# A change to a kernel

A Trainium2 kernel in raw Bass. Each change is traced through the code before it is run; then its result is given, and at the end why.

## The inputs

From the reference program:

~~~python
kernel_name = 'mk_gnn_ffn_d1_gnn_r8_7a94a8'
_drawn_inputs = setup_inputs
def setup_inputs(seed: int=0):
    np.random.seed(seed)
    _w = jnp.asarray
    def _rec_inputs():
        import jax
        import jax.numpy as jnp
        _gk = jax.random.key(seed)
        x = -0.0003713 + 1 * jax.random.normal(jax.random.fold_in(_gk, 1), (6250, 256), jnp.float32)
        src = jax.random.randint(jax.random.fold_in(_gk, 2), (100000,), 0, 6250, jnp.int32)
        dst = jnp.minimum((6250 * jax.random.uniform(jax.random.fold_in(_gk, 3), (100000,)) ** 2.0).astype(jnp.int32), 49999)
        _o = jnp.argsort(dst, stable=True)
        src = src[_o]
        dst = dst[_o]
        return (x, src, dst)
    x, src, dst = _rec_inputs()
    def _L0_gnn_setup():
        import jax, jax.numpy as jnp
        import numpy as np
        N, E, D_IN, D_OUT = (6250, 200000, 256, 256)
        key = jax.random.key(seed)
        k1, k2, k3, k4, k5, k6 = jax.random.split(key, 6)
        x = jax.random.normal(k1, (N, D_IN), dtype=jnp.float32)
        edge_index = jax.random.randint(k2, (2, E), 0, N, dtype=jnp.int64)
        s = 1.0 / np.sqrt(D_IN)
        W1 = jax.random.uniform(k3, (D_OUT, D_IN), minval=-s, maxval=s, dtype=jnp.float32)
        b1 = jax.random.uniform(k4, (D_OUT,), minval=-s, maxval=s, dtype=jnp.float32)
        W2 = jax.random.uniform(k5, (D_OUT, D_IN), minval=-s, maxval=s, dtype=jnp.float32)
        b2 = jax.random.uniform(k6, (D_OUT,), minval=-s, maxval=s, dtype=jnp.float32)
        return {'x': x, 'W1': W1, 'b1': b1, 'W2': W2, 'b2': b2, 'edge_index': edge_index}
    _L0_gnn_all = _L0_gnn_setup()
    _L0_gnn_in = {k: v for k, v in _L0_gnn_all.items() if k in ('W1', 'b1', 'W2', 'b2')}
    del _L0_gnn_all
    def _L0_ffn_setup():
        import jax, jax.numpy as jnp
        import numpy as np
        B, S, D, H, E, K = (8, 1024, 256, 1024, 8, 2)
        key = jax.random.key(seed)
        ks = jax.random.split(key, 7)
        s_in = 1.0 / np.sqrt(D)
        s_hid = 1.0 / np.sqrt(H)
        return {'x': jax.random.normal(ks[0], (B, S, D), dtype=jnp.float32), 'Wg': jax.random.uniform(ks[1], (E, D), jnp.float32, -s_in, s_in), 'bg': jax.random.uniform(ks[2], (E,), jnp.float32, -s_in, s_in), 'W1': jax.random.uniform(ks[3], (E, H, D), jnp.float32, -s_in, s_in), 'b1': jax.random.uniform(ks[4], (E, H), jnp.float32, -s_in, s_in), 'W2': jax.random.uniform(ks[5], (E, D, H), jnp.float32, -s_hid, s_hid), 'b2': jax.random.uniform(ks[6], (E, D), jnp.float32, -s_hid, s_hid)}
    _L0_ffn_all = _L0_ffn_setup()
    _L0_ffn_in = {k: v for k, v in _L0_ffn_all.items() if k in ('Wg', 'bg', 'W1', 'b1', 'W2', 'b2')}
    del _L0_ffn_all
    return {'x': x, 'src': src, 'dst': dst, 'L0_gnn_W1': _L0_gnn_in['W1'], 'L0_gnn_b1': _L0_gnn_in['b1'], 'L0_gnn_W2': _L0_gnn_in['W2'], 'L0_gnn_b2': _L0_gnn_in['b2'], 'L0_ffn_Wg': _L0_ffn_in['Wg'], 'L0_ffn_bg': _L0_ffn_in['bg'], 'L0_ffn_W1': _L0_ffn_in['W1'], 'L0_ffn_b1': _L0_ffn_in['b1'], 'L0_ffn_W2': _L0_ffn_in['W2'], 'L0_ffn_b2': _L0_ffn_in['b2']}
def setup_inputs(seed=0):
    import zlib
    import numpy as np
    out = dict(_drawn_inputs(seed))
    spreads = {}
    factors = {'L0_ffn_b1': 6.405, 'L0_ffn_b2': 5.036}
    for name, (base, spread) in spreads.items():
        noise = np.random.default_rng([zlib.crc32(name.encode()), seed]).standard_normal(out[name].shape)
        drawn = base * np.exp(spread * noise) if base else spread * noise
        out[name] = jnp.asarray(drawn.astype(out[name].dtype))
    for name, factor in factors.items():
        out[name] = (out[name] * factor).astype(out[name].dtype)
    return out
~~~

## The kernel

This version passes the check below. Parts that the changes do not touch are left out, as marked.

~~~python
from contextlib import ExitStack
import concourse.bass as bass
from concourse import mybir
ALU = mybir.AluOpType
ACT = mybir.ActivationFunctionType
AX = mybir.AxisListType
F32 = mybir.dt.float32
F16 = mybir.dt.float16
I32 = mybir.dt.int32
U16 = mybir.dt.uint16
ENG = mybir.EngineType
P = 128
N = 6250
D = 256
DK = D // P
H = 1024
HB = H // P
E = 8
K = 2
EDGES = 100000
NT = -(-N // P)
TAIL = N - (NT - 1) * P
U = 7
NB = NT // U
NP = NT * P
W = D + 1
EPS = 1e-5
EP = 125
EC = EDGES // EP
COLS = [144, 328, 328]
def most_blocks(n, buckets, size):
    return (n + buckets * (size - 1)) // size
R = 16
CH = [-(-most_blocks(EP * c, NT, P) // R) * R for c in COLS]
CH0 = [sum(CH[:g]) for g in range(len(CH))]
NCH = sum(CH)
CMAX, CHMAX = max(COLS), max(CH)
PU = 8
LOOK = 2
NPS = 4
T = 256
TT = T // P
TILES = most_blocks(K * N, E, T)
TILES += TILES % 2
SLOTS = TILES * T
SC = SLOTS // P
RU = 14
RING = [4] * len(COLS) + [2]
class Count:
    def __init__(self):
        self.at = 0
        self.k = 0
    def enter(self, i, per):
        self.before, self.per = self.at + self.k, per
        self.at, self.k = self.before + i * per, 0
    def leave(self, trips):
        assert self.k == self.per
        self.at, self.k = self.before + trips * self.per, 0
    def value(self):
        return self.at + self.k
    def up(self):
        self.k += 1
        return self.value()
def gnn_moe(nc, x, src, dst, gw1t, gw2t, gb1, gb2, wgt, bg, w1, b1, w2, b2, out):
    ytab = nc.dram_tensor("ytab", [NP, D], F32, kind="Internal").ap()
    xtab = nc.dram_tensor("xtab", [NP, D], F32, kind="Internal").ap()
    ztab = nc.dram_tensor("ztab", [K * N + SLOTS, D], F32, kind="Internal").ap()
    with ExitStack() as ctx:
        def sb(name, shape, dt=F32):
            return ctx.enter_context(nc.sbuf_tensor(name, shape, dt))
        def sem(name):
            return ctx.enter_context(nc.semaphore(name))
        bank = [ctx.enter_context(nc.psum_tensor(f"bank{i}", [P, 512], F32)) for i in range(8)]
        ident = sb("ident", [P, P])
        ones = sb("ones", [P, P])
        before = sb("before", [P, P])
        iota = sb("iota", [P, P])
        iota_q = sb("iota_q", [P, P], F16)
        iota_c = sb("iota_c", [P, CHMAX], F16)
        zero16 = sb("zero16", [P, P], F16)
# ... lines 81 to 99 left out
        rowidx = sb("rowidx", [P, NCH], I32)
        local = sb("local", [P, NCH + LOOK])
        offs = sb("offs", [1, NCH], I32)
        stage = sb("stage", [P, R], I32)
        onehot = sb("onehot", [P, NPS, P])
        tot = sb("tot", [P, NT])
# ... lines 106 to 108 left out
        base = sb("base", [P, NT])
        ge = sb("ge", [P, CHMAX])
        ohq = sb("ohq", [P, 4, P], F16)
        ohc = sb("ohc", [P, 4, CHMAX], F16)
        val = sb("val", [P, 4, 2, P], F16)
# ... lines 114 to 122 left out
        def take(n, dt=F32):
            a = room[0]
            room[0] += n
            assert room[0] <= 10752
            v = arena[:, a:a + n]
            return v if dt is F32 else v.bitcast(dt)
        rows = take(R * W).rearrange("p (r w) -> p r w", w=W)
        src_i, dst_i = take(EC, I32), take(EC, I32)
        blk16 = take(EC // 2, F16)
        val1, val2 = take(EC), take(EC)
        pos, pos_c, pos_q = take(CMAX), take(CMAX), take(CMAX)
        tmp_i = take(EC, I32)
        inb = take(U * CMAX // 2, U16).rearrange("p (u c) -> p u c", u=U)
# ... lines 136 to 139 left out
        sel = [take(NT * E).rearrange("p (t e) -> p t e", e=E) for _ in range(3)]
        cum = take(E * NT).rearrange("p (e t) -> p e t", t=NT)
# ... lines 142 to 146 left out
        tok_c, tok_q, tok_v1, tok_v2 = (take(NT * K) for _ in range(4))
# ... lines 148 to 160 left out
        G = range(len(COLS))
        s_const, s_tail0, s_x, s_edge, s_w = (sem(n) for n in ("consts", "tail_zeroed", "x_in", "edges_in", "weights_in"))
# ... lines 163 to 169 left out
        s_qc = [sem(f"onehots{g}") for g in G] + [sem("onehots_e")]
        s_val = [sem(f"scaled{g}") for g in G] + [sem("scaled_e")]
        s_pl = [sem(f"placed{g}") for g in G] + [sem("placed_e")]
        s_tab = sem("tables_ready")
# ... lines 174 to 176 left out
        s_v = sem("vector_steps")
        s_stage, s_oh, s_agg, s_sum = sem("staged"), sem("onehot_ready"), sem("chunk_multiplied"), sem("chunk_summed")
        s_row = [sem(f"rows_in{r}") for r in range(R)]
# ... lines 180 to 183 left out
        s_pass = sem("passed")
# ... lines 185 to 193 left out
        block = ctx.enter_context(nc.Block())
# ... lines 195 to 257 left out
        def _(pool):
# ... lines 259 to 274 left out
            pool.memset(agg[:, :], 0.0).then_inc(s_const, 1)
            pool.memset(rows[:, :, D:W], 1.0).then_inc(s_const, 1)
            pool.memset(local[:, NCH:NCH + LOOK], 0.0).then_inc(s_const, 1)
            pool.wait_ge(s_w, 16 * 6)
# ... lines 279 to 285 left out
            def gathers(i, first):
                for r in range(R):
                    if r % (R // 2) == 0:
                        pool.wait_ge(s_stage, i * 2 + r // (R // 2) + 1)
                    if not first:
                        pool.wait_ge(s_agg, (i - 1) * R + r + 1)
                        pool.sem_inc(s_pass)
                    pool.indirect_dma_start(out=rows[:, r, 0:D], out_offset=None, in_=ytab[:, :],
                                            in_offset=bass.IndirectOffsetOnAxis(ap=stage[:, r:r + 1], axis=0)).then_inc(s_row[r], 16)
            gathers(0, True)
            with pool.Fori(1, NCH // R) as i:
                gathers(i, False)
# ... lines 298 to 323 left out
        def _(act):
# ... lines 325 to 327 left out
            def linear_out(i, first):
                for u in range(U + 1):
                    if u < U:
                        act.wait_ge(s_tr, i * U + u + 1)
                        act.activation(xnT[:, u, :], bank[u % 2][:, 0:D], ACT.Copy).then_inc(s_xT, 1)
                    if u > 0:
                        act.wait_ge(s_mm, i * U + u)
                        if u == 1 and not first:
                            act.wait_ge(s_yst, i * 16)
                        act.activation(yout[:, u - 1, :], bank[4 + (u - 1) % 2][:, 0:D], ACT.Copy).then_inc(s_y, 1)
# ... lines 338 to 340 left out
            def scaled(g, c, w, lanes, v1, v2):
                act.wait_ge(s_qc[g], 2 * c + 1)
                if w is not None:
                    act.wait_ge(s_pl[g], w)
                act.activation(val[0:lanes, w_slot[0], 0, :], ohq[0:lanes, w_slot[0], :], ACT.Copy, scale=v1)
                act.activation(val[0:lanes, w_slot[0], 1, :], ohq[0:lanes, w_slot[0], :], ACT.Copy, scale=v2).then_inc(s_val[g], 1)
            w_slot = [0]
            def scale_columns(g, lanes, trips, unroll, v1, v2, c0):
                for u in range(unroll):
                    w_slot[0] = u % RING[g]
                    scaled(g, u, None if u < RING[g] else u - RING[g] + 1, lanes, v1[0:lanes, c0 + u:c0 + u + 1], v2[0:lanes, c0 + u:c0 + u + 1])
                with act.Fori(1, trips) as i:
                    for u in range(unroll):
                        w_slot[0] = u % RING[g]
                        scaled(g, i * unroll + u, i * unroll + u - RING[g] + 1, lanes,
                               v1[0:lanes, bass.ds(i * unroll + u + c0, 1)], v2[0:lanes, bass.ds(i * unroll + u + c0, 1)])
            for g in G:
                scale_columns(g, EP, COLS[g] // PU, PU, val1, val2, sum(COLS[:g]))
            act.wait_ge(s_tab, len(COLS))
            def staging(i, first):
                for h in range(2):
                    if not first:
                        act.wait_ge(s_agg, (i - 1) * R + (h + 1) * (R // 2))
                    act.activation(stage[:, h * (R // 2):(h + 1) * (R // 2)], rowidx[:, bass.ds(i * R + h * (R // 2), R // 2)],
                                   ACT.Copy).then_inc(s_stage, 1)
            staging(0, True)
            with act.Fori(1, NCH // R) as i:
                staging(i, False)
# ... lines 369 to 376 left out
            scale_columns(len(COLS), P, NT * K // RU, RU, tok_v1, tok_v2, 0)
# ... lines 378 to 409 left out
        def _(pe):
# ... lines 411 to 419 left out
            def bucket_sums(g, lanes, nb):
                pe.wait_ge(s_tot[g], NB if g < len(CH) else 1)
                pe.matmul(bank[6][0:nb, 0:1], tot[0:lanes, 0:nb], ones[0:lanes, 0:1], start=True, stop=True).then_inc(s_nb[g], 1)
                pe.wait_ge(s_nch[g], 1)
                pe.matmul(bank[6][0:nb, 0:1], before[0:nb, 0:nb], nbuck[0:nb, 1:2], start=True, stop=True).then_inc(s_sc[g], 1)
                pe.wait_ge(s_dg[g], 1)
                pe.matmul(bank[6][0:lanes, 0:nb], before[0:lanes, 0:lanes], tot[0:lanes, 0:nb], start=True, stop=False)
                pe.matmul(bank[6][0:lanes, 0:nb], ones[0:nb, 0:lanes], diag[0:nb, 0:nb], start=False, stop=True)
                n = CH[g] if g < len(CH) else TILES
                pe.matmul(bank[7][0:1, 0:n], ones[0:nb, 0:1], ge[0:nb, 0:n], start=True, stop=True).then_inc(s_bs[g], 1)
            def place(g, lanes, trips, unroll, n):
                for v in range(2):
                    pe.matmul(bank[4 + v][:, 0:n], zero16[0:lanes, :], iota_c[0:lanes, 0:n], start=True, stop=False)
                with pe.Fori(0, trips) as i:
                    for u in range(unroll):
                        c = i * unroll + u
                        pe.wait_ge(s_qc[g], 2 * c + 2)
                        pe.wait_ge(s_val[g], c + 1)
                        for v in range(2):
                            mm = pe.matmul(bank[4 + v][:, 0:n], val[0:lanes, u % RING[g], v, :], ohc[0:lanes, u % RING[g], 0:n], start=False, stop=False)
                        mm.then_inc(s_pl[g], 1)
                for v in range(2):
                    mm = pe.matmul(bank[4 + v][:, 0:n], zero16[0:lanes, :], iota_c[0:lanes, 0:n], start=False, stop=True)
                mm.then_inc(s_pl[g], 1)
            bucket_sums(0, EP, NT)
            def linear(i):
# ... lines 446 to 464 left out
            for g in G:
                if g:
                    bucket_sums(g, EP, NT)
                place(g, EP, COLS[g] // PU, PU, CH[g])
            def multiply(i, first):
                for r in range(R):
                    n = i * R + r
                    pe.wait_ge(s_row[r], i * 16 + 16)
                    pe.wait_ge(s_oh, n + 1)
                    if not (first and r < NPS):
                        pe.wait_ge(s_sum, n - NPS + 1)
                    pe.matmul(bank[r % NPS][:, 0:W], onehot[:, r % NPS, :], rows[:, r, :], start=True, stop=True).then_inc(s_agg, 1)
            pe.wait_ge(s_add, NT)
            multiply(0, True)
            with pe.Fori(1, NCH // R) as i:
                multiply(i, False)
            pe.wait_ge(s_sum, NCH)
            def gates(i):
                for u in range(U + 1):
                    if u < U:
                        transposes(i, u, s_xn2, s_tr2, s_xT2)
                    if u > 0:
                        m = u - 1
                        pe.wait_ge(s_xT2, i * U + m + 1)
                        if m == 0 and not isinstance(i, int):
                            pe.wait_ge(s_gadd, i)
                        for k in range(DK):
                            mm = pe.matmul(bank[2][:, m * E:(m + 1) * E], xnT[:, m, k * P:(k + 1) * P], gate_w[:, k, :],
                                           start=(k == 0), stop=(k == DK - 1))
                        mm.then_inc(s_gate, 1)
# ... lines 495 to 498 left out
            place(len(COLS), P, NT * K // RU, RU, SC)
# ... lines 500 to 548 left out
        def _(v):
            n = Count()
            def step(ins):
                ins.then_inc(s_v, 1)
                v.wait_ge(s_v, n.up())
# ... lines 554 to 563 left out
            def bucket_starts(g, lanes, nb, size, shift):
                v.wait_ge(s_nb[g], 1)
                step(v.tensor_scalar(nbuck_i[0:nb, 0:1], bank[6][0:nb, 0:1], float(size - 1), None, ALU.add))
                step(v.tensor_scalar(nbuck_i[0:nb, 1:2], nbuck_i[0:nb, 0:1], shift, None, ALU.logical_shift_right))
                v.tensor_copy(nbuck[0:nb, 1:2], nbuck_i[0:nb, 1:2]).then_inc(s_nch[g], 1)
                v.wait_ge(s_sc[g], 1)
                step(v.tensor_copy(nbuck[0:nb, 2:3], bank[6][0:nb, 0:1]))
                v.tensor_scalar(diag[0:nb, 0:nb], ident[0:nb, 0:nb], nbuck[0:nb, 2:3], float(size), ALU.mult, ALU.mult)
                m = CH[g] if g < len(CH) else TILES
                v.tensor_scalar(ge[0:nb, 0:m], iota_c[0:nb, 0:m], nbuck[0:nb, 2:3], None, ALU.is_ge).then_inc(s_dg[g], 1)
                v.wait_ge(s_bs[g], 1)
                step(v.tensor_scalar(base[0:lanes, 0:nb], bank[6][0:lanes, 0:nb], -1.0, None, ALU.add))
            def ranks(g):
                c0, C = sum(COLS[:g]), COLS[g]
                b16 = blk16[0:EP, c0:c0 + C]
                with v.Fori(0, NB) as i:
                    for u in range(U):
                        ins = v.tensor_scalar(inb[0:EP, u, 0:C], b16, iota[0:EP, bass.ds(i * U + u, 1)], None, ALU.is_equal, ALU.add,
                                              accum_out=tot[0:EP, bass.ds(i * U + u, 1)])
                    ins.then_inc(s_tot[g], 1)
                    v.wait_ge(s_tot[g], i + 1)
                bucket_starts(g, EP, NT, P, 7)
                step(v.memset(zeros[:, :], 0.0))
                step(v.tensor_scalar(offs[0:1, CH0[g]:CH0[g] + CH[g]], bank[7][0:1, 0:CH[g]], -1.0, float(W), ALU.add, ALU.mult))
                with v.Fori(0, NB) as i:
                    n.enter(i, 3 * U)
                    v.wait_ge(s_v, n.value())
                    for u in range(U):
                        ins = v.tensor_scalar(inb[0:EP, u, 0:C], b16, iota[0:EP, bass.ds(i * U + u, 1)], None, ALU.is_equal)
                        ins.then_inc(s_v, 1)
                        last = n.up()
                    v.wait_ge(s_v, last)
                    for u in range(U + 1):
                        if u < U:
                            if u > 1:
                                v.wait_ge(s_v, n.value())
                            v.tensor_tensor_scan(bank[6 + u % 2][0:EP, 0:C], inb[0:EP, u, 0:C], zeros[0:EP, 0:C],
                                                 base[0:EP, bass.ds(i * U + u, 1)], ALU.add, ALU.add).then_inc(s_v, 1)
                            scanned = n.up()
                        if u > 0:
                            v.wait_ge(s_v, prev if u < U else n.value())
                            v.sem_inc(s_pass)
                            v.copy_predicated(pos[0:EP, 0:C], inb[0:EP, u - 1, 0:C], bank[6 + (u - 1) % 2][0:EP, 0:C]).then_inc(s_v, 1)
                            n.up()
                        prev = scanned
                n.leave(NB)
                v.wait_ge(s_v, n.value())
                ti = tmp_i[0:EP, 0:C]
                step(v.tensor_copy(got_i[0:EP, 0:C], pos[0:EP, 0:C]))
                step(v.tensor_scalar(ti, got_i[0:EP, 0:C], 7, None, ALU.logical_shift_right))
                step(v.tensor_copy(pos_c[0:EP, 0:C], ti))
                step(v.tensor_scalar(ti, got_i[0:EP, 0:C], P - 1, None, ALU.bitwise_and))
                step(v.tensor_copy(pos_q[0:EP, 0:C], ti))
            got_i = got[:, 5, :]
            zeros = ge
            def onehots(g, lanes, c, u, m, q, cc, wait):
                if wait:
                    v.wait_ge(s_pl[g], c - RING[g] + 1)
                v.tensor_scalar(ohq[0:lanes, u % RING[g], :], iota_q[0:lanes, :], q, None, ALU.is_equal).then_inc(s_qc[g], 1)
                v.tensor_scalar(ohc[0:lanes, u % RING[g], 0:m], iota_c[0:lanes, 0:m], cc, None, ALU.is_equal).then_inc(s_qc[g], 1)
            def place_columns(g, lanes, trips, unroll, m, q, cc):
                for u in range(unroll):
                    onehots(g, lanes, u, u, m, q[0:lanes, u:u + 1], cc[0:lanes, u:u + 1], u >= RING[g])
                with v.Fori(1, trips) as i:
                    for u in range(unroll):
                        c = i * unroll + u
                        onehots(g, lanes, c, u, m, q[0:lanes, bass.ds(c, 1)], cc[0:lanes, bass.ds(c, 1)], True)
                v.wait_ge(s_pl[g], trips * unroll + 1)
            def edge_tables(g):
                a, m = CH0[g], CH[g]
                w = [got[:, k, 0:m] for k in range(5)]
                step(v.tensor_scalar(w[0], bank[4][:, 0:m], -1.0, None, ALU.add))
                step(v.tensor_copy(w[1], bank[5][:, 0:m]))
                step(v.tensor_scalar(w[2], w[1], 7, None, ALU.logical_shift_right))
                step(v.tensor_scalar(w[3], w[1], P - 1, None, ALU.bitwise_and))
                step(v.scalar_tensor_tensor(out=w[4], in0=w[0], scalar=8.0, in1=w[2], op0=ALU.mult, op1=ALU.add))
                v.tensor_scalar(rowidx[:, a:a + m], w[4], 0.0, None, ALU.max)
                step(v.tensor_scalar(w[1], w[0], 0.0, -1000.0, ALU.is_lt, ALU.mult))
                v.tensor_tensor(local[:, a:a + m], w[3], w[1], ALU.add).then_inc(s_tab, 1)
            def moments(s_ready):
                with v.Fori(0, NB) as i:
                    n.enter(i, 2)
                    for u in range(U):
                        ins = v.bn_stats(stats[:, u, :], node[:, bass.ds(i * U + u, 1), :].rearrange("p a d -> p (a d)"))
                    step(ins)
                    v.sem_inc(s_pass)
                    for u in range(U):
                        ins = v.bn_aggr(mvt[:, u, :], stats[:, u, :])
                    step(ins)
                    v.tensor_copy(mv[:, bass.ds(i * U, U), :], mvt[:, :, :]).then_inc(s_ready, 1)
                n.leave(NB)
# ... lines 655 to 660 left out
            ranks(0)
# ... lines 662 to 678 left out
            for g in G:
                if g:
                    ranks(g)
                place_columns(g, EP, COLS[g] // PU, PU, CH[g], pos_q, pos_c)
                edge_tables(g)
            def one_hot(c, r, wait):
                if wait:
                    v.wait_ge(s_agg, c - NPS + 1)
                v.tensor_scalar(onehot[:, r % NPS, :], iota[:, :], local[:, bass.ds(c, 1)], None, ALU.is_equal).then_inc(s_oh, 1)
            def sums(i, first):
                _, at = nc.values_load_multi_w_load_instructions(
                    offs[0:1, bass.ds(i * R, R)], engines=[ENG.DVE], min_val=0, max_val=(NT - 1) * W,
                    skip_runtime_bounds_check_because="a count of at most NT - 1 blocks, times W")
                for r in range(R):
                    c = i * R + r
                    one_hot(c + LOOK, r + LOOK, not (first and r + LOOK < NPS))
                    v.wait_ge(s_agg, c + 1)
                    if not (first and r == 0):
                        v.wait_ge(s_sum, c)
                    a = agg[:, bass.ds(at[r], W)]
                    v.tensor_tensor(a, a, bank[r % NPS][:, 0:W], ALU.add).then_inc(s_sum, 1)
            for c in range(LOOK):
                one_hot(c, c, False)
            sums(0, True)
            with v.Fori(1, NCH // R) as i:
                sums(i, False)
# ... lines 705 to 752 left out
            step(v.memset(zeros[:, :], 0.0))
            for e in range(E):
                ins = v.tensor_tensor_scan(cum[:, e, :], sel[K][:, :, e], zeros[:, 0:NT], base[:, e:e + 1], ALU.add, ALU.add)
# ... lines 756 to 783 left out
            place_columns(g, P, NT * K // RU, RU, SC, tok_q, tok_c)
# ... lines 785 to 831 left out
def kernel(**inputs):
# ... lines 833 to 848 left out
    args = [nc.dram_tensor(f"in_{k}", v.shape, mybir.dt.from_np(v.dtype), kind="ExternalInput").ap() for k, v in arrays.items()]
    o = nc.dram_tensor("out_0", (N, D), F32, kind="ExternalOutput").ap()
# ... lines 851 to 854 left out
~~~

## The check

Each version is built for the chip and then run in the instruction-level simulator with its race detector on. The run must end, and the outputs must be finite and agree with the reference within bounds. A version can fail by a data race, a semaphore race, a deadlock, NaN or inf, wrong values, a read of memory that it has not written, or a refusal by the build. The simulator fills memory that was never written with NaN and refuses most reads of bytes that still belong to an earlier tile.

## Change 1, to the kernel above

~~~diff
--- before.py
+++ after.py
@@ -27,7 +27,7 @@
 EPS = 1e-5
 EP = 125
 EC = EDGES // EP
-COLS = [144, 328, 328]
+COLS = [210, 295, 295]
 def most_blocks(n, buckets, size):
     return (n + buckets * (size - 1)) // size
 R = 16
@@ -35,8 +35,8 @@
 CH0 = [sum(CH[:g]) for g in range(len(CH))]
 NCH = sum(CH)
 CMAX, CHMAX = max(COLS), max(CH)
-PU = 8
-LOOK = 2
+PER = [16, 32, 24]
+LOOPED = [c // p * p for c, p in zip(COLS, PER)]
 NPS = 4
 T = 256
 TT = T // P
@@ -50,9 +50,9 @@
     def __init__(self):
         self.at = 0
         self.k = 0
-    def enter(self, i, per):
+    def enter(self, i, per, first=0):
         self.before, self.per = self.at + self.k, per
-        self.at, self.k = self.before + i * per, 0
+        self.at, self.k = self.before + (i - first) * per, 0
     def leave(self, trips):
         assert self.k == self.per
         self.at, self.k = self.before + trips * self.per, 0
@@ -98,16 +98,18 @@
         gate_w = sb("gate_w", [P, DK, E])
         gate_b = sb("gate_b", [P, E])
         rowidx = sb("rowidx", [P, NCH], I32)
-        local = sb("local", [P, NCH + LOOK])
+        minus = sb("minus", [P, NCH])
         offs = sb("offs", [1, NCH], I32)
         stage = sb("stage", [P, R], I32)
+        away = sb("away", [P, 2, P])
         onehot = sb("onehot", [P, NPS, P])
         tot = sb("tot", [P, NT])
         nbuck = sb("nbuck", [P, 4])
         nbuck_i = sb("nbuck_i", [P, 2], I32)
         diag = sb("diag", [P, NT])
-        base = sb("base", [P, NT])
+        base = sb("base", [P, len(COLS), NT])
         ge = sb("ge", [P, CHMAX])
+        zeros = sb("zeros", [P, CMAX], F16)
         ohq = sb("ohq", [P, 4, P], F16)
         ohc = sb("ohc", [P, 4, CHMAX], F16)
         val = sb("val", [P, 4, 2, P], F16)
@@ -132,7 +134,7 @@
         val1, val2 = take(EC), take(EC)
         pos, pos_c, pos_q = take(CMAX), take(CMAX), take(CMAX)
         tmp_i = take(EC, I32)
-        inb = take(U * CMAX // 2, U16).rearrange("p (u c) -> p u c", u=U)
+        inb = take(U * (CMAX + CMAX % 2) // 2, U16).rearrange("p (u c) -> p u c", u=U)
         room[0] = 0
         score = take(NT * E).rearrange("p (t e) -> p t e", e=E)
         pair = [take(NT * E * E).rearrange("p (t e f) -> p t e f", e=E, f=E) for _ in range(2)]
@@ -175,7 +177,7 @@
         s_xn, s_tr, s_xT = sem("normed"), sem("transposed"), sem("xT_ready")
         s_mm, s_bias, s_add, s_y, s_yst = (sem(n) for n in ("linear_done", "biased", "self_added", "y_copied", "y_stored"))
         s_v = sem("vector_steps")
-        s_stage, s_oh, s_agg, s_sum = sem("staged"), sem("onehot_ready"), sem("chunk_multiplied"), sem("chunk_summed")
+        s_stage, s_away, s_oh, s_agg, s_sum = (sem(n) for n in ("staged", "distances", "onehot_ready", "chunk_multiplied", "chunk_summed"))
         s_row = [sem(f"rows_in{r}") for r in range(R)]
         s_mv2, s_std2, s_xn2, s_tr2, s_xT2 = (sem(n) for n in ("moments2", "std2", "normed2", "transposed2", "xT2_ready"))
         s_gate, s_gadd, s_xst = sem("gates_done"), sem("gates_read"), sem("xtab_stored")
@@ -191,6 +193,30 @@
         x_v = x[0:(NT - 1) * P, :].rearrange("(t p) d -> p t d", p=P)
         y_v = ytab.rearrange("(i u p) d -> i p u d", u=U, p=P)
         xt_v = xtab.rearrange("(i u p) d -> i p u d", u=U, p=P)
+        def aggregate(eng, trip, last_columns, begin, ranks=None, placed=lambda g: None):
+            for g in G:
+                begin(g)
+                lo, hi = CH0[g] // R, (CH0[g] + CH[g]) // R
+                if g == 0:
+                    trip(0, True)
+                    lo = 1
+                if g + 1 < len(COLS):
+                    if ranks:
+                        ranks(g + 1, lo, NB)
+                    else:
+                        with eng.Fori(lo, lo + NB) as i:
+                            trip(i, False)
+                    lo += NB
+                    trip(lo, False, g + 1, 0, True)
+                    m = LOOPED[g + 1] // PER[g + 1]
+                    with eng.Fori(1, m) as t:
+                        trip(lo + t, False, g + 1, t, False)
+                    lo += m
+                    last_columns(g + 1)
+                    placed(g + 1)
+                if lo < hi:
+                    with eng.Fori(lo, hi) as i:
+                        trip(i, False)
         block = ctx.enter_context(nc.Block())
         @block.sync
         def _(sp):
@@ -274,7 +300,7 @@
                                pattern=[[1, E], [-1, E]], channel_multiplier=0).then_inc(s_const, 1)
             pool.memset(agg[:, :], 0.0).then_inc(s_const, 1)
             pool.memset(rows[:, :, D:W], 1.0).then_inc(s_const, 1)
-            pool.memset(local[:, NCH:NCH + LOOK], 0.0).then_inc(s_const, 1)
+            pool.memset(zeros[:, :], 0.0).then_inc(s_const, 1)
             pool.wait_ge(s_w, 16 * 6)
             pool.tensor_tensor(gb[:, 0], gb[:, 0], gb[:, 1], ALU.add).then_inc(s_const, 1)
             pool.wait_ge(s_const, 14)
@@ -284,17 +310,24 @@
                                    gb[:, 0:1, :].to_broadcast([P, U, D]), ALU.add).then_inc(s_bias, 1)
             pool.wait_ge(s_yst, 16 * NB)
             def gathers(i, first):
-                for r in range(R):
-                    if r % (R // 2) == 0:
-                        pool.wait_ge(s_stage, i * 2 + r // (R // 2) + 1)
+                for h in range(2):
                     if not first:
-                        pool.wait_ge(s_agg, (i - 1) * R + r + 1)
-                        pool.sem_inc(s_pass)
-                    pool.indirect_dma_start(out=rows[:, r, 0:D], out_offset=None, in_=ytab[:, :],
-                                            in_offset=bass.IndirectOffsetOnAxis(ap=stage[:, r:r + 1], axis=0)).then_inc(s_row[r], 16)
-            gathers(0, True)
-            with pool.Fori(1, NCH // R) as i:
-                gathers(i, False)
+                        pool.wait_ge(s_agg, (i - 1) * R + (h + 1) * (R // 2))
+                    pool.tensor_copy(stage[:, h * (R // 2):(h + 1) * (R // 2)],
+                                     rowidx[:, bass.ds(i * R + h * (R // 2), R // 2)]).then_inc(s_stage, 1)
+                    pool.wait_ge(s_stage, i * 2 + h + 1)
+                    pool.sem_inc(s_pass)
+                    for r in range(h * (R // 2), (h + 1) * (R // 2)):
+                        pool.indirect_dma_start(out=rows[:, r, 0:D], out_offset=None, in_=ytab[:, :],
+                                                in_offset=bass.IndirectOffsetOnAxis(ap=stage[:, r:r + 1], axis=0)).then_inc(s_row[r], 16)
+            for g in G:
+                pool.wait_ge(s_tab, g + 1)
+                lo, hi = CH0[g] // R, (CH0[g] + CH[g]) // R
+                if g == 0:
+                    gathers(0, True)
+                    lo = 1
+                with pool.Fori(lo, hi) as i:
+                    gathers(i, False)
             pool.wait_ge(s_xst, 16 * NB)
             pool.wait_ge(s_tr2, NT)
             def fetch(j, b, wait):
@@ -338,34 +371,41 @@
             linear_out(0, True)
             with act.Fori(1, NB) as i:
                 linear_out(i, False)
-            def scaled(g, c, w, lanes, v1, v2):
-                act.wait_ge(s_qc[g], 2 * c + 1)
-                if w is not None:
-                    act.wait_ge(s_pl[g], w)
-                act.activation(val[0:lanes, w_slot[0], 0, :], ohq[0:lanes, w_slot[0], :], ACT.Copy, scale=v1)
-                act.activation(val[0:lanes, w_slot[0], 1, :], ohq[0:lanes, w_slot[0], :], ACT.Copy, scale=v2).then_inc(s_val[g], 1)
-            w_slot = [0]
-            def scale_columns(g, lanes, trips, unroll, v1, v2, c0):
-                for u in range(unroll):
-                    w_slot[0] = u % RING[g]
-                    scaled(g, u, None if u < RING[g] else u - RING[g] + 1, lanes, v1[0:lanes, c0 + u:c0 + u + 1], v2[0:lanes, c0 + u:c0 + u + 1])
-                with act.Fori(1, trips) as i:
-                    for u in range(unroll):
-                        w_slot[0] = u % RING[g]
-                        scaled(g, i * unroll + u, i * unroll + u - RING[g] + 1, lanes,
-                               v1[0:lanes, bass.ds(i * unroll + u + c0, 1)], v2[0:lanes, bass.ds(i * unroll + u + c0, 1)])
-            for g in G:
-                scale_columns(g, EP, COLS[g] // PU, PU, val1, val2, sum(COLS[:g]))
-            act.wait_ge(s_tab, len(COLS))
-            def staging(i, first):
-                for h in range(2):
-                    if not first:
-                        act.wait_ge(s_agg, (i - 1) * R + (h + 1) * (R // 2))
-                    act.activation(stage[:, h * (R // 2):(h + 1) * (R // 2)], rowidx[:, bass.ds(i * R + h * (R // 2), R // 2)],
-                                   ACT.Copy).then_inc(s_stage, 1)
-            staging(0, True)
-            with act.Fori(1, NCH // R) as i:
-                staging(i, False)
+            def scaled(g, c, u, lanes, q, first):
+                act.wait_ge(s_qc[g], 3 * c + 1)
+                if not (first and u < RING[g]):
+                    act.wait_ge(s_pl[g], c - RING[g] + 1)
+                act.activation(val[0:lanes, u % RING[g], 0, :], ohq[0:lanes, u % RING[g], :], ACT.Copy, scale=q).then_inc(s_val[g], 1)
+            def column(g, t, u, first):
+                c = t * PER[g] + u
+                at = bass.ds(c + sum(COLS[:g]), 1)
+                scaled(g, c, u, EP, val1[0:EP, at], first)
+            def last_columns(g):
+                for c in range(LOOPED[g], COLS[g]):
+                    column(g, 0, c, False)
+            def own_loop(g):
+                for u in range(PER[g]):
+                    column(g, 0, u, True)
+                with act.Fori(1, LOOPED[g] // PER[g]) as t:
+                    for u in range(PER[g]):
+                        column(g, t, u, False)
+                last_columns(g)
+            def one_hots(i, first, g=None, t=None, first_t=False):
+                for r in range(R):
+                    c = i * R + r
+                    for a in ([0, 1] if r == 0 else [r + 1] if r + 1 < R else []):
+                        if not (first and a < 2):
+                            act.wait_ge(s_oh, i * R + a - 1)
+                        act.activation(away[:, a % 2, :], iota[:, :], ACT.Abs, bias=minus[:, bass.ds(i * R + a, 1)]).then_inc(s_away, 1)
+                    act.wait_ge(s_away, c + 1)
+                    if not (first and r < NPS):
+                        act.wait_ge(s_agg, c - NPS + 1)
+                    act.activation(onehot[:, r % NPS, :], away[:, r % 2, :], ACT.Relu, bias=1.0, scale=-1.0).then_inc(s_oh, 1)
+                    if g is not None:
+                        for u in range(r * PER[g] // R, (r + 1) * PER[g] // R):
+                            column(g, t, u, first_t)
+            own_loop(0)
+            aggregate(act, one_hots, last_columns, lambda g: act.wait_ge(s_tab, g + 1))
             act.wait_ge(s_mv2, NB)
             act.activation(std[:, :], mv[:, :, 1], ACT.Sqrt, bias=eps[:, 0:1]).then_inc(s_std2, 1)
             with act.Fori(0, NB) as i:
@@ -374,7 +414,12 @@
                     act.activation(xnT[:, u, :], bank[u % 2][:, 0:D], ACT.Copy).then_inc(s_xT2, 1)
             act.wait_ge(s_dif, 1)
             act.activation(ex[:, :], top[:, 1], ACT.Exp).then_inc(s_exp, 1)
-            scale_columns(len(COLS), P, NT * K // RU, RU, tok_v1, tok_v2, 0)
+            g = len(COLS)
+            for u in range(RU):
+                scaled(g, u, u, P, tok_v1[:, u:u + 1], True)
+            with act.Fori(1, NT * K // RU) as t:
+                for u in range(RU):
+                    scaled(g, t * RU + u, u, P, tok_v1[:, bass.ds(t * RU + u, 1)], False)
             act.wait_ge(s_route, 1)
             def gstaging(j, b, wait):
                 if wait:
@@ -427,21 +472,24 @@
                 pe.matmul(bank[6][0:lanes, 0:nb], ones[0:nb, 0:lanes], diag[0:nb, 0:nb], start=False, stop=True)
                 n = CH[g] if g < len(CH) else TILES
                 pe.matmul(bank[7][0:1, 0:n], ones[0:nb, 0:1], ge[0:nb, 0:n], start=True, stop=True).then_inc(s_bs[g], 1)
-            def place(g, lanes, trips, unroll, n):
+            def place_ends(g, lanes, n, start):
                 for v in range(2):
-                    pe.matmul(bank[4 + v][:, 0:n], zero16[0:lanes, :], iota_c[0:lanes, 0:n], start=True, stop=False)
-                with pe.Fori(0, trips) as i:
-                    for u in range(unroll):
-                        c = i * unroll + u
-                        pe.wait_ge(s_qc[g], 2 * c + 2)
-                        pe.wait_ge(s_val[g], c + 1)
-                        for v in range(2):
-                            mm = pe.matmul(bank[4 + v][:, 0:n], val[0:lanes, u % RING[g], v, :], ohc[0:lanes, u % RING[g], 0:n], start=False, stop=False)
-                        mm.then_inc(s_pl[g], 1)
+                    mm = pe.matmul(bank[4 + v][:, 0:n], zero16[0:lanes, :], iota_c[0:lanes, 0:n], start=start, stop=not start)
+                if not start:
+                    mm.then_inc(s_pl[g], 1)
+            def place(g, lanes, c, u, n):
+                pe.wait_ge(s_qc[g], 3 * c + 3)
+                pe.wait_ge(s_val[g], c + 1)
                 for v in range(2):
-                    mm = pe.matmul(bank[4 + v][:, 0:n], zero16[0:lanes, :], iota_c[0:lanes, 0:n], start=False, stop=True)
+                    mm = pe.matmul(bank[4 + v][:, 0:n], val[0:lanes, u % RING[g], v, :], ohc[0:lanes, u % RING[g], 0:n],
+                                   start=False, stop=False, skip_group_check=True)
                 mm.then_inc(s_pl[g], 1)
-            bucket_sums(0, EP, NT)
+            def last_columns(g):
+                for c in range(LOOPED[g], COLS[g]):
+                    place(g, EP, c, c, CH[g])
+                place_ends(g, EP, CH[g], False)
+            for g in G:
+                bucket_sums(g, EP, NT)
             def linear(i):
                 for u in range(U + 1):
                     if u < U:
@@ -462,11 +510,15 @@
             with pe.Fori(1, NB) as i:
                 linear(i)
             pe.wait_ge(s_y, NT)
-            for g in G:
-                if g:
-                    bucket_sums(g, EP, NT)
-                place(g, EP, COLS[g] // PU, PU, CH[g])
-            def multiply(i, first):
+            place_ends(0, EP, CH[0], True)
+            with pe.Fori(0, LOOPED[0] // PER[0]) as t:
+                for u in range(PER[0]):
+                    place(0, EP, t * PER[0] + u, u, CH[0])
+            last_columns(0)
+            def multiply(i, first, g=None, t=None, first_t=False):
+                if first_t:
+                    pe.wait_ge(s_tab, g)
+                    place_ends(g, EP, CH[g], True)
                 for r in range(R):
                     n = i * R + r
                     pe.wait_ge(s_row[r], i * 16 + 16)
@@ -474,10 +526,12 @@
                     if not (first and r < NPS):
                         pe.wait_ge(s_sum, n - NPS + 1)
                     pe.matmul(bank[r % NPS][:, 0:W], onehot[:, r % NPS, :], rows[:, r, :], start=True, stop=True).then_inc(s_agg, 1)
+                    if g is not None:
+                        for u in range(r * PER[g] // R, (r + 1) * PER[g] // R):
+                            place(g, EP, t * PER[g] + u, u, CH[g])
             pe.wait_ge(s_add, NT)
-            multiply(0, True)
-            with pe.Fori(1, NCH // R) as i:
-                multiply(i, False)
+            aggregate(pe, multiply, last_columns, lambda g: None)
+            pe.wait_ge(s_sum, NCH)
             pe.wait_ge(s_sum, NCH)
             def gates(i):
                 for u in range(U + 1):
@@ -496,7 +550,12 @@
             with pe.Fori(1, NB) as i:
                 gates(i)
             bucket_sums(len(COLS), P, E)
-            place(len(COLS), P, NT * K // RU, RU, SC)
+            g = len(COLS)
+            place_ends(g, P, SC, True)
+            with pe.Fori(0, NT * K // RU) as t:
+                for u in range(RU):
+                    place(g, P, t * RU + u, u, SC)
+            place_ends(g, P, SC, False)
             def turn(j, b, half, first):
                 pe.wait_ge(s_g2[b], (half + 1) * 16 * TT)
                 if not first:
@@ -572,41 +631,40 @@
                 m = CH[g] if g < len(CH) else TILES
                 v.tensor_scalar(ge[0:nb, 0:m], iota_c[0:nb, 0:m], nbuck[0:nb, 2:3], None, ALU.is_ge).then_inc(s_dg[g], 1)
                 v.wait_ge(s_bs[g], 1)
-                step(v.tensor_scalar(base[0:lanes, 0:nb], bank[6][0:lanes, 0:nb], -1.0, None, ALU.add))
-            def ranks(g):
+                step(v.tensor_scalar(base[0:lanes, g % len(CH), 0:nb], bank[6][0:lanes, 0:nb], -1.0, None, ALU.add))
+            def totals(g):
                 c0, C = sum(COLS[:g]), COLS[g]
-                b16 = blk16[0:EP, c0:c0 + C]
                 with v.Fori(0, NB) as i:
                     for u in range(U):
-                        ins = v.tensor_scalar(inb[0:EP, u, 0:C], b16, iota[0:EP, bass.ds(i * U + u, 1)], None, ALU.is_equal, ALU.add,
-                                              accum_out=tot[0:EP, bass.ds(i * U + u, 1)])
+                        ins = v.tensor_scalar(inb[0:EP, u, 0:C], blk16[0:EP, c0:c0 + C], iota[0:EP, bass.ds(i * U + u, 1)], None,
+                                              ALU.is_equal, ALU.add, accum_out=tot[0:EP, bass.ds(i * U + u, 1)])
                     ins.then_inc(s_tot[g], 1)
                     v.wait_ge(s_tot[g], i + 1)
                 bucket_starts(g, EP, NT, P, 7)
-                step(v.memset(zeros[:, :], 0.0))
                 step(v.tensor_scalar(offs[0:1, CH0[g]:CH0[g] + CH[g]], bank[7][0:1, 0:CH[g]], -1.0, float(W), ALU.add, ALU.mult))
-                with v.Fori(0, NB) as i:
-                    n.enter(i, 3 * U)
-                    v.wait_ge(s_v, n.value())
-                    for u in range(U):
-                        ins = v.tensor_scalar(inb[0:EP, u, 0:C], b16, iota[0:EP, bass.ds(i * U + u, 1)], None, ALU.is_equal)
-                        ins.then_inc(s_v, 1)
-                        last = n.up()
-                    v.wait_ge(s_v, last)
-                    for u in range(U + 1):
-                        if u < U:
-                            if u > 1:
-                                v.wait_ge(s_v, n.value())
-                            v.tensor_tensor_scan(bank[6 + u % 2][0:EP, 0:C], inb[0:EP, u, 0:C], zeros[0:EP, 0:C],
-                                                 base[0:EP, bass.ds(i * U + u, 1)], ALU.add, ALU.add).then_inc(s_v, 1)
-                            scanned = n.up()
-                        if u > 0:
-                            v.wait_ge(s_v, prev if u < U else n.value())
-                            v.sem_inc(s_pass)
-                            v.copy_predicated(pos[0:EP, 0:C], inb[0:EP, u - 1, 0:C], bank[6 + (u - 1) % 2][0:EP, 0:C]).then_inc(s_v, 1)
-                            n.up()
-                        prev = scanned
-                n.leave(NB)
+            def ranks(g, i):
+                c0, C = sum(COLS[:g]), COLS[g]
+                v.wait_ge(s_v, n.value())
+                for u in range(U):
+                    v.tensor_scalar(inb[0:EP, u, 0:C], blk16[0:EP, c0:c0 + C], iota[0:EP, bass.ds(i * U + u, 1)], None,
+                                    ALU.is_equal).then_inc(s_v, 1)
+                    last = n.up()
+                v.wait_ge(s_v, last)
+                for u in range(U + 1):
+                    if u < U:
+                        if u > 1:
+                            v.wait_ge(s_v, n.value())
+                        v.tensor_tensor_scan(bank[6 + u % 2][0:EP, 0:C], inb[0:EP, u, 0:C], zeros[0:EP, 0:C],
+                                             base[0:EP, g, bass.ds(i * U + u, 1)], ALU.add, ALU.add).then_inc(s_v, 1)
+                        scanned = n.up()
+                    if u > 0:
+                        v.wait_ge(s_v, prev if u < U else n.value())
+                        v.sem_inc(s_pass)
+                        v.copy_predicated(pos[0:EP, 0:C], inb[0:EP, u - 1, 0:C], bank[6 + (u - 1) % 2][0:EP, 0:C]).then_inc(s_v, 1)
+                        n.up()
+                    prev = scanned
+            def positions(g):
+                C = COLS[g]
                 v.wait_ge(s_v, n.value())
                 ti = tmp_i[0:EP, 0:C]
                 step(v.tensor_copy(got_i[0:EP, 0:C], pos[0:EP, 0:C]))
@@ -615,21 +673,23 @@
                 step(v.tensor_scalar(ti, got_i[0:EP, 0:C], P - 1, None, ALU.bitwise_and))
                 step(v.tensor_copy(pos_q[0:EP, 0:C], ti))
             got_i = got[:, 5, :]
-            zeros = ge
-            def onehots(g, lanes, c, u, m, q, cc, wait):
-                if wait:
+            def onehots(g, lanes, c, u, m, q, cc, value, first):
+                if not (first and u < RING[g]):
                     v.wait_ge(s_pl[g], c - RING[g] + 1)
-                v.tensor_scalar(ohq[0:lanes, u % RING[g], :], iota_q[0:lanes, :], q, None, ALU.is_equal).then_inc(s_qc[g], 1)
-                v.tensor_scalar(ohc[0:lanes, u % RING[g], 0:m], iota_c[0:lanes, 0:m], cc, None, ALU.is_equal).then_inc(s_qc[g], 1)
-            def place_columns(g, lanes, trips, unroll, m, q, cc):
-                for u in range(unroll):
-                    onehots(g, lanes, u, u, m, q[0:lanes, u:u + 1], cc[0:lanes, u:u + 1], u >= RING[g])
-                with v.Fori(1, trips) as i:
-                    for u in range(unroll):
-                        c = i * unroll + u
-                        onehots(g, lanes, c, u, m, q[0:lanes, bass.ds(c, 1)], cc[0:lanes, bass.ds(c, 1)], True)
-                v.wait_ge(s_pl[g], trips * unroll + 1)
+                    v.wait_ge(s_val[g], c - RING[g] + 1)
+                k = u % RING[g]
+                v.tensor_scalar(ohq[0:lanes, k, :], iota_q[0:lanes, :], q, None, ALU.is_equal).then_inc(s_qc[g], 1)
+                v.tensor_scalar(val[0:lanes, k, 1, :], iota_q[0:lanes, :], q, value, ALU.is_equal, ALU.mult).then_inc(s_qc[g], 1)
+                v.tensor_scalar(ohc[0:lanes, k, 0:m], iota_c[0:lanes, 0:m], cc, None, ALU.is_equal).then_inc(s_qc[g], 1)
+            def column(g, t, u, first):
+                c = t * PER[g] + u
+                one, at = bass.ds(c, 1), bass.ds(c + sum(COLS[:g]), 1)
+                onehots(g, EP, c, u, CH[g], pos_q[0:EP, one], pos_c[0:EP, one], val2[0:EP, at], first)
+            def last_columns(g):
+                for c in range(LOOPED[g], COLS[g]):
+                    column(g, 0, c, False)
             def edge_tables(g):
+                v.wait_ge(s_pl[g], COLS[g] + 1)
                 a, m = CH0[g], CH[g]
                 w = [got[:, k, 0:m] for k in range(5)]
                 step(v.tensor_scalar(w[0], bank[4][:, 0:m], -1.0, None, ALU.add))
@@ -638,8 +698,8 @@
                 step(v.tensor_scalar(w[3], w[1], P - 1, None, ALU.bitwise_and))
                 step(v.scalar_tensor_tensor(out=w[4], in0=w[0], scalar=8.0, in1=w[2], op0=ALU.mult, op1=ALU.add))
                 v.tensor_scalar(rowidx[:, a:a + m], w[4], 0.0, None, ALU.max)
-                step(v.tensor_scalar(w[1], w[0], 0.0, -1000.0, ALU.is_lt, ALU.mult))
-                v.tensor_tensor(local[:, a:a + m], w[3], w[1], ALU.add).then_inc(s_tab, 1)
+                step(v.tensor_scalar(w[1], w[0], 0.0, 1000.0, ALU.is_lt, ALU.mult))
+                v.tensor_tensor(minus[:, a:a + m], w[1], w[3], ALU.subtract).then_inc(s_tab, 1)
             def moments(s_ready):
                 with v.Fori(0, NB) as i:
                     n.enter(i, 2)
@@ -658,7 +718,13 @@
                 t = bass.ds(i * U + u, 1)
                 v.tensor_scalar(xn[:, u, :], node[:, t, :].rearrange("p a d -> p (a d)"), mv[:, t, 0:1].rearrange("p a d -> p (a d)"),
                                 rstd[:, t], ALU.subtract, ALU.mult).then_inc(s_done, 1)
-            ranks(0)
+            for g in G:
+                totals(g)
+            with v.Fori(0, NB) as i:
+                n.enter(i, 3 * U)
+                ranks(0, i)
+            n.leave(NB)
+            positions(0)
             v.wait_ge(s_x, 16 * 5)
             moments(s_mv)
             v.wait_ge(s_std, 1)
@@ -676,32 +742,35 @@
                     normalise(i + 1, u, s_tr, False, s_xn)
             for u in range(U):
                 self_add(NB - 1, u)
-            for g in G:
-                if g:
-                    ranks(g)
-                place_columns(g, EP, COLS[g] // PU, PU, CH[g], pos_q, pos_c)
-                edge_tables(g)
-            def one_hot(c, r, wait):
-                if wait:
-                    v.wait_ge(s_agg, c - NPS + 1)
-                v.tensor_scalar(onehot[:, r % NPS, :], iota[:, :], local[:, bass.ds(c, 1)], None, ALU.is_equal).then_inc(s_oh, 1)
-            def sums(i, first):
+            for u in range(PER[0]):
+                column(0, 0, u, True)
+            with v.Fori(1, LOOPED[0] // PER[0]) as t:
+                for u in range(PER[0]):
+                    column(0, t, u, False)
+            last_columns(0)
+            edge_tables(0)
+            def sums(i, first, g=None, t=None, first_t=False):
                 _, at = nc.values_load_multi_w_load_instructions(
                     offs[0:1, bass.ds(i * R, R)], engines=[ENG.DVE], min_val=0, max_val=(NT - 1) * W,
                     skip_runtime_bounds_check_because="a count of at most NT - 1 blocks, times W")
                 for r in range(R):
                     c = i * R + r
-                    one_hot(c + LOOK, r + LOOK, not (first and r + LOOK < NPS))
                     v.wait_ge(s_agg, c + 1)
                     if not (first and r == 0):
                         v.wait_ge(s_sum, c)
                     a = agg[:, bass.ds(at[r], W)]
                     v.tensor_tensor(a, a, bank[r % NPS][:, 0:W], ALU.add).then_inc(s_sum, 1)
-            for c in range(LOOK):
-                one_hot(c, c, False)
-            sums(0, True)
-            with v.Fori(1, NCH // R) as i:
-                sums(i, False)
+                    if g is not None:
+                        for u in range(r * PER[g] // R, (r + 1) * PER[g] // R):
+                            column(g, t, u, first_t)
+            def ranks_beside(g, lo, trips):
+                with v.Fori(0, trips) as t:
+                    n.enter(t, 3 * U)
+                    sums(t + lo, False)
+                    ranks(g, t)
+                n.leave(trips)
+                positions(g)
+            aggregate(v, sums, last_columns, lambda g: None, ranks_beside, edge_tables)
             v.wait_ge(s_sum, NCH)
             step(v.tensor_scalar(rcnt[:, :], agg3[:, :, D], 1.0, None, ALU.max))
             step(v.reciprocal(rcnt[:, :], rcnt[:, :]))
@@ -750,9 +819,8 @@
             v.tensor_reduce(tot[:, 0:E], sel[K].rearrange("p t e -> p e t"), AX.X, ALU.add).then_inc(s_tot[g], 1)
             bucket_starts(g, P, E, T, 8)
             step(v.tensor_scalar(texp[0:1, :], bank[7][0:1, 0:TILES], -1.0, None, ALU.add))
-            step(v.memset(zeros[:, :], 0.0))
             for e in range(E):
-                ins = v.tensor_tensor_scan(cum[:, e, :], sel[K][:, :, e], zeros[:, 0:NT], base[:, e:e + 1], ALU.add, ALU.add)
+                ins = v.tensor_tensor_scan(cum[:, e, :], sel[K][:, :, e], zeros[:, 0:NT], base[:, 0, e:e + 1], ALU.add, ALU.add)
             step(ins)
             for k in range(K):
                 step(v.tensor_tensor(prod, sel[k], cum.rearrange("p e t -> p t e"), ALU.mult))
@@ -781,7 +849,16 @@
             step(v.tensor_scalar(prob[:, 1], ex, 1.0, None, ALU.add))
             step(v.reciprocal(prob[:, 0], prob[:, 1]))
             step(v.tensor_tensor(prob[:, 1], ex, prob[:, 0], ALU.mult))
-            place_columns(g, P, NT * K // RU, RU, SC, tok_q, tok_c)
+            def token_column(t, u, first):
+                c = t * RU + u
+                one = bass.ds(c, 1)
+                onehots(g, P, c, u, SC, tok_q[:, one], tok_c[:, one], tok_v2[:, one], first)
+            for u in range(RU):
+                token_column(0, u, True)
+            with v.Fori(1, NT * K // RU) as t:
+                for u in range(RU):
+                    token_column(t, u, False)
+            v.wait_ge(s_pl[g], NT * K + 1)
             w = [got[:, k, 0:SC] for k in range(6)]
             step(v.tensor_scalar(w[0], bank[4][:, 0:SC], -1.0, None, ALU.add))
             step(v.tensor_copy(w[1], bank[5][:, 0:SC]))
~~~

### Trace

1. Hunks in order.
 - `COLS` becomes [210, 295, 295]; `PER` and `LOOPED` replace `PU` and `LOOK`.
 - `Count.enter` gains `first=0`.
 - `local` becomes `minus` ([P, NCH]). `away`, `zeros` and a three-group `base` are new.
 - `inb` is padded to an even width. `s_away` is new.
 - `aggregate` is shared by ACT, PE and Vector, and interleaves trips with `ranks` and `column`.
 - Pool: `zeros` is cleared, `stage` is now filled by Pool, and gathers are split by group behind `s_tab`.
 - ACT: `scaled` writes one half of `val`; `one_hots` makes `away` and `onehot` from `minus`.
 - PE: `bucket_sums` for all groups comes first, then `place_ends`, `place` and `multiply` with columns.
 - Vector: `totals`, `ranks`, `positions`, three-part `onehots`, `edge_tables` writing `minus`, `sums` with columns, `ranks_beside`, `token_column`.

2. Constants. NT = 49, NB = 7.
 - Group 0: 125·210 = 26250, plus 49·127 = 6223, gives 32473; // 128 = 253, rounded to 256.
 - Groups 1 and 2: 36875 + 6223 = 43098; // 128 = 336, a multiple of 16.
 - So CH = [256, 336, 336], CH0 = [0, 256, 592], NCH = 928.
 - In trips of R = 16 the groups are 0..15, 16..36 and 37..57.
 - LOOPED = [208, 288, 288], with 2, 7 and 7 columns left over.

3. Space. The printed first arena layout sums to 4112 + 1600 + 400 + 1600 + 885 + 800 + 1036 = 10433 words, under 10752 if it starts at 0. It is below the old 10644 from the same start. `inb` has 2072 halves = 7·296, so its reshape works. Per-partition additions are 1024 B (`away`), 392 B (`base`) and 590 B (`zeros`), while the `CHMAX` buffers shrink from 368 to 336 columns. A 336-column fp32 output fits a 512-word bank.

4. Do the three `totals` overwrite shared buffers too early? `bucket_starts` waits `s_bs[g]` after PE has read `tot`, `diag` and `ge`. It then copies bank 6 to `base[..., g % len(CH), ...]`, and `offs` takes bank 7, each under `step`. PE's next `bucket_sums` waits for `s_tot[g+1]` = 7, which follows those steps. This closes.

5. Pool gathers. For trip i, half h, Pool waits `s_agg >= (i - 1) * R + (h + 1) * 8`. The half's old rows have then been multiplied, so their DMAs had landed and used their `stage` columns. The copy is followed by `pool.wait_ge(s_stage, i * 2 + h + 1)`. This covers the cross-core staleness the Trainium skill describes (GPSIMD Engine Reference). The operands are SBUF, legal for Pool.

6. `onehots` slots. At column c Vector waits `s_pl[g] >= c - 3`, so PE has finished column c − 4 in that slot, and also `s_val[g] >= c - 3`. PE waits `3c + 3` and `c + 1`. Leftover columns are called with u equal to c, and the entries of `PER` are multiples of 4, so `c % 4` and `u % 4` agree. The ring closes.

7. `away` slots. At chunk index a, ACT waits `s_oh >= i * R + a - 1`, so the one-hot that read the same slot two chunks before is complete. `onehot[r % 4]` waits `s_agg >= c - 3`. These waits hold, but none concerns who wrote `minus`; the writer is `edge_tables(g)`, columns CH0[g] to CH0[g] + CH[g].

8. `aggregate` by hand, g = 0: lo = 0, hi = 16.
 - `trip(0, True)`, then lo = 1.
 - The ranks section runs trips 1..7, then lo = 8.
 - `trip(8, ..., 1, 0, True)` follows.
 - m = 288 // 32 = 9, so `eng.Fori(1, m)` runs t = 1..8, giving trips 9..16.
 - lo becomes 17, while hi is 16.

 Is trip 16 really outside group 0? It covers chunks 256..271, and CH0[1] = 256. It belongs to group 1. The budget 1 + 7 + 9 = 17 exceeds the 16 trips. `if lo < hi` only skips the remainder; nothing trims the loop.

9. ACT in trip 16, t = 8. `aggregate` has called `begin(0)`, which waits `s_tab >= 1`. `begin(1)`, waiting for 2, comes only after this loop and `last_columns(1)`. At r = 0 the code takes a = 0 and a = 1: waits of `s_oh` 255 and 256, both met by ACT's earlier one-hots for chunks 0..255. It then runs `act.activation(away..., ACT.Abs, bias=minus[:, bass.ds(i * R + a, 1)])` on columns 256 and 257.

10. Has anything written those columns? `minus` is a new SBUF tensor. Its printed writer is `v.tensor_tensor(minus[:, a:a + m], ...)` in `edge_tables`; the old clear of `local` is now of `zeros`. `edge_tables(0)` writes 0..255. `edge_tables(1)` is reached through `placed(1)` after Vector's own trip 16, and waits `s_pl[1] >= 296`. That needs columns 256..287, which ACT must scale after this read. So the read precedes the write on every schedule, and the bytes are unwritten.

11. Does a stall come before this read? In trips 8..15, Vector sums chunk c before column work, PE multiplies c before placing, and ACT makes one-hot c before scaling. Each column needs only the agg of its own chunk and earlier placements. PE's `place_ends(1)` waits `s_tab >= 1`, which is set. Pool's group 0 gathers serve chunks up to 255. ACT therefore reaches trip 16.

12. What follows? PE at chunk 256 waits `s_row[0] >= 272`, the gather of trip 16. Pool issues that only after `s_tab >= 2`. Vector waits `s_agg >= 257` inside `sums(16)`, before it can reach `edge_tables(1)`. Pool, PE and Vector wait in a circle, so the run would hang if the read were tolerated.

13. Group 1: lo = 16, ranks to 23, m = 288 // 24 = 12 gives 35, below 37. That budget fits, but trip 16 would also be executed a second time. The PE's duplicated `pe.wait_ge(s_sum, NCH)` is harmless.

14. Weighing. The overrun of group 0 by one trip is certain. Its first effect is ACT reading `minus[:, 256]` and `minus[:, 257]`, which hold NaN fill; the hang behind `s_tab` comes later. The forecast is a read of never-written memory, with deadlock as the next candidate should that read go unreported, and NaN as another name for the same event. The left-out lines cannot supply the values, since group 1's positions are not yet placed.

Verdict before the run: it reads memory that it has not written, or goes out of bounds (chance of passing: 2 in 100).

### Result

The version read memory that it had not written, or went out of bounds.

~~~text
RuntimeError: Attempt to read data for sbuf tensor minus (id: 32) accessed memory that's uninitialized
~~~

## Trying a fix

Step 8 found it: 32 in `PER` makes group 0 take 17 trips against 16, so ACT reads `minus` (id 32 is only the tensor's number) from column 256 uninitialized. Group 1's columns must fit eight trips; 36 per trip does this, keeping the 288 looped columns.

~~~diff
--- before.py
+++ after.py
@@ -36,5 +36,5 @@
 NCH = sum(CH)
 CMAX, CHMAX = max(COLS), max(CH)
-PER = [16, 32, 24]
+PER = [16, 36, 24]
 LOOPED = [c // p * p for c, p in zip(COLS, PER)]
 NPS = 4
~~~

`288 // 36` is 8, so group 0 takes 1 + 7 + 8 = 16 trips and `begin(1)` precedes chunk 256 on ACT. 36 is a multiple of the ring depth 4, and the slices `r * 36 // 16` cover 0..35 once. Buffers and the seven leftover columns stay as they were. The remaining risk is a fault hidden behind the early stop, such as a wait for Pool's `zeros` on left-out lines or an ordering in the new handshakes. Chance of passing: 84 in 100.

The patched version passed the check.

The run confirms that 16 trips for group 0 cure the reported fault and that no second fault showed in the check; the patched version was not run on a chip. It gives up no overlap: the same 288 looped columns stay spread over trips, with nine in every four chunks instead of two per chunk. `aggregate` still lacks a check that `lo <= hi`, a place to mend if `COLS` or `PER` moves again.

## Why change 1 failed

The rule comes from the code and the simulator's refusal of never-written bytes: a trip may read `minus` only for chunks whose group's `edge_tables` has run. Before the change, Vector made the one-hots in program order after all three `edge_tables` calls, and ACT staged only after `act.wait_ge(s_tab, len(COLS))`.

A chip would be harmed, by the code (not run): Pool, PE and Vector would wait in the circle of step 12.

The trace in hindsight. The forecast was right, and steps 8 and 10 decided it; both hold.

The result settles that the build accepted the version and that ACT's read is met before any hang. The hang of step 12 was not reached by the run. The patched version lacks it, and also lacks the second execution of trip 16 named in step 13. Step 3's total assumed that the arena starts at 0, which rests on left-out lines; the run got past the build.

To carry over. When one loop's work is spread over another's trips, as here, add up the fixed trips (`NB` + `LOOPED[g + 1] // PER[g + 1]`, and 1 more in group 0) for each group but the last and compare with that group's `CH[g] // R`, because a guard such as `if lo < hi` does not stop an overrun.
